# A change to a kernel

A Trainium2 kernel in Tile for eight cores. Each change is traced through the code before it is run; then its result is given, and at the end why.

## The inputs

From the reference program:

~~~python
kernel_name = 'mk_xattn_ffn_d1_seqx_r2_a49de9'
~~~

The reference program's inputs, by name, type and shape, before any split over the cores:

~~~text
x: bfloat16 [2, 2048, 512]
ctx_768: bfloat16 [2, 77, 384]
L0_xattn_Wq: bfloat16 [512, 512]
L0_xattn_Wk: bfloat16 [384, 512]
L0_xattn_Wv: bfloat16 [384, 512]
L0_xattn_Wo: bfloat16 [512, 512]
L0_xattn_bo: bfloat16 [512]
L0_ffn_gate_w: bfloat16 [8, 512]
L0_ffn_w1: bfloat16 [8, 512, 2048]
L0_ffn_w2: bfloat16 [8, 2048, 512]
~~~

## The kernel

This version passes the check below.

~~~python
import numpy as np
import ml_dtypes
import concourse.bass as bass
from concourse import mybir
from concourse.libnrt import (
    PhysicalAddress,
    get_dma_mask_from_physical,
    logical_to_physical_core_id,
    physical_to_logical_core_id,
)
DT = mybir.dt
BF = DT.bfloat16
F32 = DT.float32
I32 = DT.int32
I16 = DT.int16
U32 = DT.uint32
ACT = mybir.ActivationFunctionType
OP = mybir.AluOpType
AX = mybir.AxisListType
ALL8 = ("core_a", "core_b", "hbm")
G = [list(range(8))]
NB, T, D, H, DH, NE, F, NK, CK = 2, 2048, 512, 8, 64, 8, 2048, 77, 384
K = 512
EPS = 1e-5
BIG = 4096.0
STEPS = [2.0**18, 2.0**13, 2.0**8, 2.0**3, 1.0]
def input_shard_spec():
    return {
        "x": (None, ALL8, None),
        "L0_ffn_w1": (ALL8, None, None),
        "L0_ffn_w2": (ALL8, None, None),
    }
def _const_bf():
    p = np.arange(128)
    tri = (p[:, None] < p[None, :]).astype(np.float64) - 1.0
    ones = np.ones((128, 128))
    iota = np.tile(p[None, :].astype(np.float64), (128, 1))
    sel = np.zeros((128, H, NK))
    for h in range(H):
        sel[h, h, :] = -1.0
    vals = np.zeros((128, 16, 2))
    vals[:, :, 0] = np.arange(16)[None, :]
    vals[:, :, 1] = p[:, None]
    parts = [tri, ones, iota, vals.reshape(128, -1)]
    offs = np.cumsum([0] + [q.shape[1] for q in parts])
    bf = ml_dtypes.bfloat16
    return np.eye(128).astype(bf), sel[:8].reshape(8, -1).astype(bf), np.concatenate(parts, 1).astype(bf), [int(o) for o in offs]
def _const_f32():
    rows = []
    for r, s in enumerate(STEPS):
        rows.append(np.arange(32) * s)
    for r, s in enumerate(STEPS):
        rows.append(np.full(32, s))
    rows.append((np.arange(32, dtype=np.int32) * (int(STEPS[0]) << 7)).view(np.float32))
    for r, s in enumerate(STEPS):
        rows.append(np.arange(32) * s - 0.5)
    return np.tile(np.concatenate(rows)[None, :], (128, 1)).astype(np.float32)
def drain(g, n=10**6):
    for _ in range(n):
        if next(g, StopIteration) is StopIteration:
            return False
    return True
def kernel(tc, ins, outs):
    nc = tc.nc
    x, ctx, out = ins["x"], ins["ctx_768"], outs[0]
    id_np, sel_np, cb_np, co = _const_bf()
    cf_np = _const_f32()
    id_d = nc.inline_tensor(id_np, name="idbf")
    sel_d = nc.inline_tensor(sel_np, name="selbf")
    cb_d = nc.inline_tensor(cb_np, name="cbf")
    fold_np = (np.arange(240)[None, :] == 112 + (np.arange(128) % 16)[:, None]).astype(ml_dtypes.bfloat16)
    fold_d = nc.inline_tensor(fold_np, name="foldbf")
    cf_d = nc.inline_tensor(cf_np, name="cf32")
    agd = [nc.dram_tensor(f"agd{b}", [T, D], BF) for b in range(NB)]
    cuts = [[(0, 256), (256, 512)], [(0, 256), (256, 384), (384, 512)]]
    dns = [[nc.dram_tensor(f"dns{b}{h}", [T, c1 - c0], BF) for h, (c0, c1) in enumerate(cuts[b])] for b in range(NB)]
    ET = mybir.EngineType
    with (
        tc.sbuf_pool(name="cst", bufs=1) as cst,
        tc.sbuf_pool(name="wk", bufs=2) as wk,
        tc.psum_pool(name="pb", bufs=5) as pb,
        tc.psum_pool(name="pt", bufs=2) as pt,
        tc.psum_pool(name="ps", bufs=1) as ps,
        tc.manual_schedule(engines={ET.PE, ET.DVE, ET.Activation, ET.Pool, ET.SP}),
    ):
        V_, A_, P_, G_ = nc.vector, nc.scalar, nc.tensor, nc.gpsimd
        identt = cst.tile([128, 128], BF, name="identt")
        selt = cst.tile([128, H * NK], BF, name="selt")
        cb = cst.tile([128, cb_np.shape[1]], BF, name="cb")
        cf = cst.tile([128, cf_np.shape[1]], F32, name="cf")
        xt = cst.tile([128, NB, 2, D], BF, name="xt")
        ctx_t = cst.tile([NK, NB, CK], BF, name="ctx_t")
        wts = cst.tile([128, 16, D], BF, name="wts")
        wq, wkk, wv, wo = wts[:, 0:4], wts[:, 4:7], wts[:, 7:10], wts[:, 10:14]
        bo = cst.tile([128, D], BF, name="bo")
        fold = cst.tile([128, 240], BF, name="fold")
        gw = cst.tile([NE, D], BF, name="gw")
        w1 = cst.tile([128, 4, F], BF, name="w1")
        w2 = cst.tile([128, 16, D], BF, name="w2")
        zt = cst.tile([128, 2, D], BF, name="zt")
        warm = cst.tile([128, 512], BF, name="warm")
        pid = nc.sync.partition_id()
        ident = identt[:]
        tri = cb[:, co[0] : co[1]]
        ones = cb[:, co[1] : co[2]]
        iota = cb[:, co[2] : co[3]]
        vals = cb[:, co[3] : co[4]].rearrange("p (c v) -> p c v", v=2)
        sel = selt[:].rearrange("p (h j) -> p h j", h=H)
        iot = [cf[:, r * 32 : (r + 1) * 32] for r in range(5)]
        first = cf[:, 320:352]
        ioth = [cf[:, 352 + r * 32 : 352 + (r + 1) * 32] for r in range(5)]
        mhalf = cst.tile([128, 2], F32, name="mhalf")
        mxz = cst.tile([128, NB, 2, 128], BF, name="mxz")
        row1 = cst.tile([128, 128], BF, name="row1")
        V_.memset(warm[:], 0.0)
        V_.memset(bo[:], 0.0)
        V_.memset(row1[:], 0.0)
        V_.memset(row1[0:1, :], 1.0)
        V_.memset(mxz[:], 0.0)
        G_.memset(selt[:], 0.0)
        G_.memset(mhalf[:], -0.5)
        kbd = cst.tile([128, NB, 4, 2 * NK], BF, name="kbd")
        v1 = cst.tile([NK, NB, H, DH + 1], BF, name="v1")
        ebase = cst.tile([128, 2, NE], F32, name="ebase")
        G_.memset(kbd[:], 0.0)
        G_.memset(v1[:, :, :, DH : DH + 1], 1.0)
        G_.memset(ebase[:], float(np.e))
        nhalf = cst.tile([128, 128], BF, name="nhalf")
        G_.memset(nhalf[:], -0.5)
        for t in range(2):
            nc.scalar.dma_start(out=xt[:, 0, t], in_=x[0, t * 128 : (t + 1) * 128, :])
        nc.scalar.dma_start(out=identt[:], in_=id_d[:, :])
        nc.sync.dma_start(out=wkk, in_=ins["L0_xattn_Wk"][:, :].rearrange("(t p) f -> p t f", p=128))
        nc.sync.dma_start(out=ctx_t[:], in_=ctx[:, :, :].rearrange("b j c -> j b c"))
        nc.sync.dma_start(out=wq, in_=ins["L0_xattn_Wq"][:, :].rearrange("(t p) f -> p t f", p=128))
        nc.scalar.dma_start(out=selt[0:8], in_=sel_d[:, :])
        nc.sync.dma_start(out=bo[0:1], in_=ins["L0_xattn_bo"][:].unsqueeze(0))
        nc.sync.dma_start(out=wv, in_=ins["L0_xattn_Wv"][:, :].rearrange("(t p) f -> p t f", p=128))
        nc.sync.dma_start(out=gw[:], in_=ins["L0_ffn_gate_w"][:, :])
        nc.sync.dma_start(out=xt[:, 1], in_=x[1].rearrange("(t p) d -> p t d", p=128))
        nc.sync.dma_start(out=wo, in_=ins["L0_xattn_Wo"][:, :].rearrange("(t p) f -> p t f", p=128))
        nc.sync.dma_start(out=cb[:], in_=cb_d[:, :])
        nc.sync.dma_start(out=cf[:], in_=cf_d[:, :])
        for q in range(4):
            nc.sync.dma_start(out=w1[:, q], in_=ins["L0_ffn_w1"][0, q * 128 : (q + 1) * 128, :])
        def warmup(n, pool=None, tag="big"):
            pw = (pool or pb).tile([128, 512], F32, name="pw", tag=tag)
            for _ in range(n):
                P_.matmul(pw[:], lhsT=warm[:, 0:128], rhs=warm[:], start=True, stop=True)
        ctxT = cst.tile([128, 3, NB, NK], BF, name="ctxT")
        def ctx_transposes():
            for b in range(NB):
                p_t = pb.tile([128, 3, 128], BF, name="p_t", tag="big")
                for t in range(3):
                    P_.transpose(p_t[:, t, :NK], ctx_t[:, b, t * 128 : (t + 1) * 128], ident[:NK, :NK])
                A_.copy(ctxT[:, :, b], p_t[:, :, :NK])
        def k_proj():
            for g in range(2):
                pk = (ps if g else pb).tile([128, 2, NB, NK], F32, name="pk", tag="s" if g else "big")
                for i in range(2):
                    for t in range(3):
                        P_.matmul(
                            pk[:, i].rearrange("p b j -> p (b j)"),
                            lhsT=wkk[:, t, (2 * g + i) * 128 : (2 * g + i + 1) * 128],
                            rhs=ctxT[:, t].rearrange("p b j -> p (b j)"),
                            start=t == 0,
                            stop=t == 2,
                        )
                views = [
                    (cp, kbd[lo : lo + 64, :, 2 * g : 2 * g + 2, c : c + NK].rearrange("p b i j -> p i b j"), pk[lo : lo + 64])
                    for cp, lo, c in ((vcp, 0, 0), (acp, 64, NK))
                ]
                for cp, dst, src in views[::-1] if g else views:
                    cp(dst, src)
        def v_proj(b, pool, tag, cp):
            pv = pool.tile([NK, H, DH], F32, name="pv", tag=tag)
            for t in range(3):
                P_.matmul(pv[:].rearrange("p h d -> p (h d)"), lhsT=ctxT[:, t, b], rhs=wv[:, t], start=t == 0, stop=t == 2)
                yield "v"
            cp(v1[:, b, :, 0:DH], pv[:])
        gwT = cst.tile([128, 4, 2, NE], BF, name="gwT")
        gc = cst.tile([NE, 2, D], BF, name="gc")
        gm = cst.tile([NE, 2], F32, name="gm")
        def gate_center():
            A_.activation(gc[:, 1], gw[:], ACT.Copy, accum_out=gm[:, 0:1])
            A_.mul(gm[:, 1:2], gm[:, 0:1], -1.0 / D)
            A_.activation(gc[:, 0], gw[:], ACT.Identity, bias=gm[:, 1:2])
        def gate_low():
            V_.scalar_tensor_tensor(gc[:, 1], gw[:], gm[:, 1:2], gc[:, 0], op0=OP.add, op1=OP.subtract)
        def gw_transposes():
            pg = ps.tile([128, 4, 2, NE], BF, name="pg", tag="s")
            for t in range(4):
                for v in range(2):
                    P_.transpose(pg[:, t, v], gc[:, v, t * 128 : (t + 1) * 128], ident[:NE, :NE])
            A_.copy(gwT[:], pg[:])
        x1 = cst.tile([128, NB, 2, D], F32, name="x1")
        def ln_stats(mv, rs, srcs):
            sts = []
            for src in srcs:
                st = wk.tile([128, 6], F32, name="st", bufs=4)
                V_.bn_stats(st[:], src)
                sts.append(st)
            yield "st"
            for i, st in enumerate(sts):
                V_.bn_aggr(mv[:, i], st[:])
            V_.tensor_scalar(rs, mv[:, :, 1], EPS, None, op0=OP.add)
            G_.tensor_tensor(rs, rs, mhalf[:, : len(sts)], op=OP.pow)
        def transpose_to(dst, src, cp):
            p_t = pt.tile([128, 4, 128], BF, name="p_t4", tag="tr")
            for t in range(4):
                P_.transpose(p_t[:, t], src[:, t * 128 : (t + 1) * 128], ident)
            cp(dst, p_t[:])
        vcp, acp = V_.tensor_copy, A_.copy
        probs, xl2 = {}, {}
        def attention(b):
            pys, sims = [], []
            def residual(t):
                py = pb.tile([128, D], F32, name="py", tag="big")
                P_.matmul(py[:], lhsT=ident, rhs=xt[:, b, t], start=True, stop=False)
                pys.append(py)
            def bias(t):
                P_.matmul(pys[t][:], lhsT=row1[:], rhs=bo[:], start=False, stop=False)
            if b == 0:
                for t in range(2):
                    residual(t)
                yield "py"
            mv = wk.tile([128, 2, 2], F32, name="mv")
            rs = wk.tile([128, 2], F32, name="rs")
            yield from ln_stats(mv[:], rs[:], [xt[:, b, 0], xt[:, b, 1]])
            yield "stats"
            xlT = wk.tile([128, 4, 256], BF, name="xlT")
            xls = []
            for t in range(2):
                xl = wk.tile([128, D], BF, name="xl")
                V_.tensor_scalar(xl[:], xt[:, b, t], mv[:, t, 0:1], rs[:, t : t + 1], op0=OP.subtract, op1=OP.mult)
                xls.append(xl)
            yield "xl"
            for t in range(2) if b == 0 else (1, 0):
                transpose_to(xlT[:, :, t * 128 : (t + 1) * 128], xls[t][:], acp if t == 1 else vcp)
                yield f"xlT{t}"
            yield "xlT"
            nm1 = wk.tile([128, 2], F32, name="nm1")
            V_.tensor_scalar(nm1[:], mv[:, :, 0], -1.0, None, op0=OP.mult)
            qT = wk.tile([128, 4, 256], BF, name="qT")
            mT = wk.tile([128, 256], BF, name="mT")
            mx = mxz[:, b]
            def qproj(i):
                pq = pb.tile([128, 256], F32, name="pq", tag="big")
                for t in range(4):
                    P_.matmul(pq[:], lhsT=wq[:, t, i * 128 : (i + 1) * 128], rhs=xlT[:, t], start=t == 0, stop=t == 3)
                acp(qT[:, i], pq[:])
            def sim(i):
                own = b == 0 and i == 3
                pe_ = (ps if own else pb).tile([NK, 2, 256], F32, name="pe_", tag="s" if own else "big")
                for a in range(2):
                    P_.matmul(pe_[:, a], lhsT=kbd[:, b, i, a * NK : (a + 1) * NK], rhs=qT[:, i], start=a == 0, stop=False)
                sims.append(pe_)
            def rowmax(t, hf):
                psm = pt.tile([128, 4, NK], F32, name="psm", tag="tr")
                for i in range(2):
                    P_.matmul(
                        psm[:, 2 * i : 2 * i + 2].rearrange("p a j -> p (a j)"),
                        lhsT=qT[:, 2 * hf + i, t * 128 : (t + 1) * 128],
                        rhs=kbd[:, b, 2 * hf + i],
                        start=True,
                        stop=True,
                    )
                V_.tensor_reduce(mx[:, t, 4 * hf : 4 * hf + 4], psm[:], axis=AX.X, op=OP.max)
            for i in range(4):
                qproj(i)
                if b == 1:
                    yield f"q{i}"
                elif i == 2:
                    rowmax(0, 0)
            if b == 0:
                rowmax(1, 0)
                sim(0)
                rowmax(0, 1)
                sim(1)
                rowmax(1, 1)
                sim(2)
                yield "mx"
            else:
                yield "q"
                for t in range(2):
                    for hf in range(2):
                        rowmax(t, hf)
                        sim(2 * t + hf)
                        yield f"mx{t}{hf}"
            def max_turn():
                p_m = pt.tile([128, 256], BF, name="p_m", tag="tr")
                for t in range(2):
                    P_.transpose(p_m[:, t * 128 : (t + 1) * 128], mx[:, t], ident)
                acp(mT[:], p_m[:])
            max_turn()
            if b == 0:
                yield "turn"
                sim(3)
            yield "mT"
            eT = []
            for i in range(4):
                for a in range(2):
                    P_.matmul(sims[i][:, a], lhsT=sel[:, 2 * i + a], rhs=mT[:], start=False, stop=a == 1)
                e = wk.tile([NK, 2, 256], BF, name="eT", bufs=4)
                A_.activation(e[:], sims[i][:], ACT.Exp, scale=DH**-0.5)
                eT.append(e)
                yield f"e{i}"
            if b == 1:
                residual(0)
                bias(0)
            yield "exp"
            aT = wk.tile([128, 4, 256], BF, name="aT", bufs=1)
            ats = {}
            def av(i):
                po = pb.tile([128, 2, 2, DH + 1], F32, name="pav", tag="big")
                for t in range(2):
                    for a in range(2):
                        P_.matmul(
                            po[:, t, a], lhsT=eT[i][:, a, t * 128 : (t + 1) * 128], rhs=v1[:, b, 2 * i + a], start=True, stop=True
                        )
                rc = wk.tile([128, 2, 2], F32, name="rc", bufs=4)
                at = wk.tile([128, 2, 2, DH], BF, name="at", bufs=4)
                V_.reciprocal(rc[:], po[:, :, :, DH])
                V_.tensor_tensor(at[:], po[:, :, :, 0:DH], rc[:].unsqueeze(3).to_broadcast([128, 2, 2, DH]), op=OP.mult)
                ats[i] = at
            def turn(i):
                p_t = pt.tile([128, 256], BF, name="p_a", tag="tr")
                for t in range(2):
                    P_.transpose(p_t[:, t * 128 : (t + 1) * 128], ats[i][:, t].rearrange("p a d -> p (a d)"), ident)
                acp(aT[:, i], p_t[:])
            def proj(i):
                for t in range(2):
                    P_.matmul(pys[t][:], lhsT=aT[:, i, t * 128 : (t + 1) * 128], rhs=wo[:, i], start=False, stop=i == 3)
            for i in range(2):
                av(i)
                if b == 0 or i == 1:
                    if b == 1:
                        residual(i)
                    bias(i)
                yield f"av{i}"
            av(2)
            yield "av2"
            turn(0)
            av(3)
            yield "av3"
            turn(1)
            proj(0)
            turn(2)
            yield "aT2"
            proj(1)
            yield "pj1"
            turn(3)
            proj(2)
            yield "aT3"
            proj(3)
            yield "wo"
            if b == 1:
                for t in range(2):
                    acp(x1[:, b, t], pys[t][:])
                yield "x1c"
            src = [x1[:, b, t] if b == 1 else pys[t][:] for t in range(2)]
            xl2[b] = wk.tile([128, 2, D], BF, name="xl2")
            xc = wk.tile([128, 2, D], BF, name="xc", bufs=1)
            mv = wk.tile([128, 2, 2], F32, name="mv2")
            nm = wk.tile([128, 2], F32, name="nm")
            rs = wk.tile([128, 2], F32, name="rs2")
            x2T = wk.tile([128, 4, 256], BF, name="x2T", bufs=1)
            sts = {}
            for t in (1, 0):
                A_.activation(xc[:, 1 - t], src[1 - t], ACT.Identity, bias=nm1[:, 1 - t : 2 - t])
                sts[t] = wk.tile([128, 6], F32, name="st", bufs=4)
                V_.bn_stats(sts[t][:], src[t])
                if b == 0:
                    yield f"st2{t}"
            yield "st2"
            def ln2_scalars():
                for t in (1, 0):
                    V_.bn_aggr(mv[:, t], sts[t][:])
                V_.tensor_scalar(rs[:], mv[:, :, 1], EPS, None, op0=OP.add)
                G_.tensor_tensor(rs[:], rs[:], mhalf[:], op=OP.pow)
                V_.tensor_scalar(nm[:], mv[:, :, 0], -1.0, None, op0=OP.mult)
            ln2_scalars()
            for t in range(2):
                transpose_to(x2T[:, :, t * 128 : (t + 1) * 128], xc[:, t], acp if t == 1 and b == 0 else vcp)
                yield f"x2T{t}"
            yield "x2T"
            psc = ps.tile([128, 2, 2, NE], F32, name="psc", tag="s")
            if b == 0:
                for t in range(2):
                    for i in range(8):
                        P_.matmul(
                            psc[:, t, 0], lhsT=x2T[:, i // 2, t * 128 : (t + 1) * 128], rhs=gwT[:, i // 2, i % 2], start=i == 0, stop=i == 7
                        )
                lg = psc[:, :, 0]
            else:
                for t in range(2):
                    for i in range(4):
                        P_.matmul(
                            psc[:, t].rearrange("p v e -> p (v e)"),
                            lhsT=x2T[:, i, t * 128 : (t + 1) * 128],
                            rhs=gwT[:, i].rearrange("p v e -> p (v e)"),
                            start=i == 0,
                            stop=i == 3,
                        )
                lgs = wk.tile([128, 2, NE], F32, name="lgs")
                lg = lgs[:]
            yield "psc"
            if b == 1:
                A_.copy(lg, psc[:, :, 0])
                V_.tensor_tensor(lg, lg, psc[:, :, 1], op=OP.add)
            def normalize():
                V_.tensor_tensor(nm[:, 1:2], nm[:, 1:2], rs[:, 1:2], op=OP.mult)
                V_.tensor_scalar(xl2[b][:, 0], src[0], nm[:, 0:1], rs[:, 0:1], op0=OP.add, op1=OP.mult)
                A_.activation(xl2[b][:, 1], src[1], ACT.Identity, bias=nm[:, 1:2], scale=rs[:, 1:2])
            if b == 1:
                normalize()
            m8 = wk.tile([128, 2], F32, name="m8")
            s8 = wk.tile([128, 2], F32, name="s8")
            e8 = wk.tile([128, 2, NE], F32, name="e8")
            pp = wk.tile([128, NE, 2], F32, name="pp")
            V_.tensor_reduce(m8[:], lg, axis=AX.X, op=OP.max, negate=True)
            if b == 0:
                V_.tensor_tensor(m8[:], m8[:], rs[:], op=OP.mult)
                for t in range(2):
                    A_.activation(
                        e8[:, t], lg[:, t], ACT.Exp, bias=m8[:, t : t + 1], scale=rs[:, t : t + 1], accum_out=s8[:, t : t + 1]
                    )
            else:
                for t in range(2):
                    V_.tensor_scalar(e8[:, t], lg[:, t], m8[:, t : t + 1], rs[:, t : t + 1], op0=OP.add, op1=OP.mult)
                G_.tensor_tensor(e8[:], ebase[:], e8[:], op=OP.pow)
                V_.tensor_reduce(s8[:], e8[:], axis=AX.X, op=OP.add)
            V_.reciprocal(s8[:], s8[:])
            V_.tensor_tensor(
                pp[:].rearrange("p e t -> p t e"), e8[:], s8[:].unsqueeze(2).to_broadcast([128, 2, NE]), op=OP.mult
            )
            probs[b] = pp
            yield "probs"
            if b == 0:
                normalize()
            for t in range(2 if b == 0 else 0):
                yield f"x1{t}"
                acp(x1[:, b, t], pys[t][:])
            yield "x1"
        V = {b: cst.tile([128, 8, 2], F32, name=f"V{b}") for b in range(NB)}
        def exchange_probs(b):
            with tc.collective(replica_groups=G, shared_outs=[V[b][:]], sems=1) as cc:
                inc = cc.remote_dma_broadcast_einops(V[b][:], probs[b][:], remote_sem=cc.sems[0], rearrange="R p S t -> S p R t")
                cc.wait_inc(cc.sems[0], inc, acquire=[V[b][:]])
        def exchange_rows(b):
            agv = agd[b][:, :].rearrange("(r t p) d -> p r t d", p=128, t=2)
            with tc.collective(replica_groups=G, shared_outs=[agv], sems=1) as cc:
                inc = cc.remote_dma_broadcast_einops(agv, xl2[b][:], remote_sem=cc.sems[0], repeat="R p t d -> S p R t d")
                cc.wait_inc(cc.sems[0], inc, acquire=[agv])
        idx, gate = {}, {}
        def topk(b):
            v = V[b][:].rearrange("p r t -> p (r t)")
            split = b == 0
            cd = 11 if split else 8
            ki = wk.tile([128, 16], I32, name="ki")
            kf = wk.tile([128, 16], F32, name="kf")
            ws = wk.tile([128, 6, 32], F32, name="ws")
            V_.tensor_copy(ws[:, 0:5], cf[:, 160:320].rearrange("p (r c) -> p r c", r=5))
            V_.memset(ws[:, 0, 0:1], 0.0)
            vv = wk.tile([128, 16, 4], BF, name="vv")
            V_.tensor_copy(vv[:, :, 0:2], vals)
            yield "prep"
            V_.tensor_scalar(ki[:], v.bitcast(I32), 7, None, op0=OP.logical_shift_right)
            df = {}
            def differences(r, lo, hi, eng=G_):
                nt = 8 if r == 4 else 32
                if lo == 0:
                    df[r] = wk.tile([128, 16, 32], F32, name=f"df{r}", bufs=1)
                eng.tensor_tensor(
                    df[r][:, lo:hi, :nt],
                    kf[:, lo:hi].unsqueeze(2).to_broadcast([128, hi - lo, nt]),
                    (ioth if split and lo else iot)[r][:, :nt].unsqueeze(1).to_broadcast([128, hi - lo, nt]),
                    op=OP.subtract,
                )
            for r in range(5):
                nt = 8 if r == 4 else 32
                cmp = wk.tile([128, 16, 32], BF, name="cmp")
                signs = split and r > 0
                if r == 0:
                    for c0 in (0, 8):
                        V_.tensor_tensor(
                            cmp[:, c0 : c0 + 8],
                            v[:, c0 : c0 + 8].unsqueeze(2).to_broadcast([128, 8, 32]),
                            first.unsqueeze(1).to_broadcast([128, 8, 32]),
                            op=OP.is_ge,
                        )
                        if c0 == 0:
                            V_.tensor_copy(kf[:], ki[:])
                            differences(1, 0, cd)
                            if not split:
                                differences(1, cd, 16)
                                for r2 in range(2, 5):
                                    differences(r2, 0, 16)
                    if split:
                        differences(1, cd, 16, V_)
                else:
                    for lo, hi in ((0, 6), (6, cd)) if split else ((0, cd),):
                        V_.tensor_scalar(cmp[:, lo:hi, :nt], df[r][:, lo:hi, :nt], ws[:, r, 0:1], None, op0=OP.is_ge)
                    if signs:
                        A_.activation(cmp[:, cd:16, :nt], df[r][:, cd:16, :nt], ACT.Sign, bias=ws[:, r, 0:1], scale=-1.0)
                    else:
                        V_.scalar_tensor_tensor(
                            cmp[:, 0:8, :nt], df[r][:, 8:16, :nt], ws[:, r, 0:1], cmp[:, 0:8, :nt], op0=OP.is_ge, op1=OP.add
                        )
                if r == 0 and not split:
                    V_.tensor_tensor(cmp[:, 0:8], cmp[:, 0:8], cmp[:, 8:16], op=OP.add)
                if r == 0:
                    V_.tensor_copy(vv[:, :, 2], v)
                    V_.tensor_tensor(vv[:, :, 3], v, vv[:, :, 2], op=OP.subtract)
                fold = not split and r in (0, 4)
                if fold:
                    V_.tensor_tensor(cmp[:, 0:4, :nt], cmp[:, 0:4, :nt], cmp[:, 4:8, :nt], op=OP.add)
                yield f"cmp{r}"
                if r == 0 and split:
                    for r2 in range(2, 5):
                        differences(r2, 0, cd)
                        differences(r2, cd, 16)
                pc = ps.tile([128, 32], F32, name="pc", tag="s")
                order = [*range(6), *range(cd, 16), *range(6, cd)] if signs else range(16 if split else 4 if fold else 8)
                for n, j in enumerate(order):
                    P_.matmul(pc[:, :nt], lhsT=nhalf[:] if signs and j >= cd else ones, rhs=cmp[:, j, :nt], start=n == 0, stop=n == len(order) - 1)
                jk = wk.tile([128, 32], F32, name="jk")
                V_.scalar_tensor_tensor(
                    jk[:, :nt],
                    pc[:, :nt],
                    float(K - 64 * (16 - cd) if signs else K),
                    ws[:, r, :nt],
                    op0=OP.is_ge,
                    op1=OP.mult,
                    accum_out=ws[:, r + 1, 0:1],
                )
            th = ws[:, 5, 0:1]
            m = wk.tile([128, 2, 16], BF, name="m")
            V_.tensor_scalar(m[:, 0], kf[:], th, None, op0=OP.is_gt)
            V_.tensor_scalar(m[:, 1], kf[:], th, None, op0=OP.is_equal)
            cs = wk.tile([128, 2, 16], BF, name="cs")
            mf = m[:].rearrange("p a c -> p (a c)")
            V_.tensor_tensor_scan(cs[:].rearrange("p a c -> p (a c)"), ones[:, :32], mf, 0.0, op0=OP.mult, op1=OP.add)
            yield "masks"
            pf = ps.tile([128, 2, 16], F32, name="pf", tag="s")
            pff = pf[:].rearrange("p a c -> p (a c)")
            P_.matmul(pff, lhsT=tri, rhs=mf, start=True, stop=False)
            P_.matmul(pff, lhsT=ones, rhs=cs[:].rearrange("p a c -> p (a c)"), start=False, stop=True)
            s2 = wk.tile([128, 2, 16], F32, name="s2")
            si = wk.tile([128, 16], I16, name="si")
            sp = wk.tile([128, 16], I16, name="sp")
            s_t = wk.tile([128, 16], I16, name="s_t")
            V_.scalar_tensor_tensor(s2[:], pf[:], -BIG, m[:], op0=OP.add, op1=OP.mult)
            V_.scalar_tensor_tensor(si[:], s2[:, 0], BIG, s2[:, 1], op0=OP.add, op1=OP.add)
            V_.tensor_scalar(s_t[:], si[:], 7, None, op0=OP.logical_shift_right)
            V_.tensor_scalar(sp[:], si[:], 127, None, op0=OP.bitwise_and)
            oht = wk.tile([128, 16, 4], BF, name="oht")
            V_.tensor_tensor(
                oht[:],
                iotm[:, 0:4, 0].unsqueeze(1).to_broadcast([128, 16, 4]),
                s_t[:].unsqueeze(2).to_broadcast([128, 16, 4]),
                op=OP.is_equal,
            )
            rh = wk.tile([128, 16, 4, 4], BF, name="rh")
            (G_ if split else V_).tensor_tensor(
                rh[:],
                oht[:].unsqueeze(2).to_broadcast([128, 16, 4, 4]),
                vv[:].unsqueeze(3).to_broadcast([128, 16, 4, 4]),
                op=OP.mult,
            )
            ohp = wk.tile([128, 128, 16], BF, name="ohp", bufs=1)
            for lo, hi in ((0, 8), (8, 12), (12, 16)):
                V_.tensor_tensor(
                    ohp[:, :, lo:hi],
                    iotm[:, :, 0 : hi - lo],
                    sp[:, lo:hi].unsqueeze(1).to_broadcast([128, 128, hi - lo]),
                    op=OP.is_equal,
                )
            yield "ohp"
            po = ps.tile([128, 4, 4], F32, name="po", tag="s")
            for c in range(16):
                P_.matmul(
                    po[:].rearrange("p v t -> p (v t)"),
                    lhsT=ohp[:, :, c],
                    rhs=rh[:, c].rearrange("p v t -> p (v t)"),
                    start=c == 0,
                    stop=c == 15,
                )
            idx[b] = wk.tile([128, 4], U32, name="idx")
            gate[b] = wk.tile([128, 4], F32, name="gate")
            for t in range(4):
                V_.tensor_scalar(
                    idx[b][:, t : t + 1], po[:, 0, t : t + 1], 128.0, po[:, 1, t : t + 1], op0=OP.mult, op1=OP.add
                )
                if b == 0:
                    yield f"idx{t}"
            os_ = wk.tile([128, 4], F32, name="os_")
            V_.tensor_copy(os_[:], po[:, 3])
            V_.tensor_tensor(gate[b][:], po[:, 2], os_[:], op=OP.add)
            yield "idx"
        iotm = cst.tile([128, 128, 8], I16, name="iotm")
        def make_iotm():
            G_.tensor_copy(iotm[:], iota.unsqueeze(2).to_broadcast([128, 128, 8]))
        xinT, xi = {}, {}
        def gather(b, ts=(0, 1, 2, 3)):
            if 0 in ts:
                xinT[b] = wk.tile([128, 4, K], BF, name="xinT")
            for t in ts:
                xi[b, t] = wk.tile([128, D], BF, name="xi", bufs=4)
                G_.indirect_dma_start(
                    out=xi[b, t][:],
                    out_offset=None,
                    in_=agd[b][:, :],
                    in_offset=bass.IndirectOffsetOnAxis(ap=idx[b][:, t : t + 1], axis=0),
                )
        def gather_T(b, t):
            transpose_to(xinT[b][:, :, t * 128 : (t + 1) * 128], xi[b, t][:], vcp)
        def ffn1_tile0(b, hT):
            for g4 in range(4):
                ph = pb.tile([128, 4, 128], F32, name="ph0", tag="big")
                for f in range(4):
                    for t in range(4):
                        P_.matmul(
                            ph[:, f],
                            lhsT=w1[:, t, (g4 * 4 + f) * 128 : (g4 * 4 + f + 1) * 128],
                            rhs=xinT[b][:, t, 0:128],
                            start=t == 0,
                            stop=t == 3,
                        )
                A_.activation(hT[:, g4 * 4 : g4 * 4 + 4, 0:128], ph[:], ACT.Gelu)
                yield "f0"
        def ffn1(b, hT, lo):
            n = K - lo
            for f in range(16):
                ph = pb.tile([128, K], F32, name="ph", tag="big")
                for t in range(4):
                    P_.matmul(ph[:, :n], lhsT=w1[:, t, f * 128 : (f + 1) * 128], rhs=xinT[b][:, t, lo:], start=t == 0, stop=t == 3)
                A_.activation(hT[:, f, lo:], ph[:, :n], ACT.Gelu)
                yield "f1"
        HD = D // 2
        scat = {}
        def scatter(b, h, t, src):
            si = G_.indirect_dma_start(
                out=dns[b][h][:, :],
                out_offset=bass.IndirectOffsetOnAxis(ap=idx[b][:, t : t + 1], axis=0),
                in_=src,
                in_offset=None,
            ).ins
            for o in scat.setdefault((b, h), []):
                tc.declare_no_dep(si, o, reason="an expert's selected tokens are distinct rows")
            scat[b, h].append(si)
        def ffn2(b, hT, h):
            c0, c1 = cuts[b][h]
            for t in range(4):
                ys = wk.tile([128, HD], BF, name="ysh", bufs=8)[:, : c1 - c0]
                p2 = pb.tile([128, c1 - c0], F32, name="p2h", tag="big")
                for f in range(16):
                    P_.matmul(p2[:], lhsT=hT[:, f, t * 128 : (t + 1) * 128], rhs=w2[:, f, c0:c1], start=f == 0, stop=f == 15)
                    if f % 4 == 3:
                        yield "f2"
                if b == 1:
                    A_.activation(ys, p2[:], ACT.Copy, scale=gate[b][:, t : t + 1])
                else:
                    V_.tensor_scalar(ys, p2[:], gate[b][:, t : t + 1], None, op0=OP.mult)
                scatter(b, h, t, ys)
        big = cst.tile([128, 8, 2, D], BF, name="a2")
        ald0 = nc.dram_tensor("ald0", [8, 128, 2, 2, D // 2], BF)
        al0 = ald0[:].rearrange("r p h t d -> p r h t d")
        al1 = wts[:].rearrange("p (r t) d -> p r t d", t=2)
        bigf = big[:].rearrange("p r t d -> p (r t d)")
        a2 = [
            [bigf[:, 16 * c0 : 16 * c1].rearrange("p (r t d) -> p r t d", r=8, t=2) for c0, c1 in cuts[b]] for b in range(NB)
        ]
        fin = cst.tile([128, 2 * D], BF, name="finh")
        fin0 = fin[:].rearrange("p (h t d) -> p h t d", h=2, t=2)
        fin1 = fin[:].rearrange("p (t d) -> p t d", t=2)
        def send_dense(cc, sems, b, h, split, done=None):
            dv = dns[b][h][:, :].rearrange("(s t p) d -> s t p d", s=8, t=2)
            if split:
                for sem, (t, q) in zip(sems, split):
                    inc = cc.remote_dma_broadcast_einops(
                        a2[b][h][q, :, t], dv[:, t, q], remote_sem=sem, local_sem=done, rearrange="R S p d -> S p R d"
                    )
                for sem, (t, q) in zip(sems, split):
                    cc.wait_inc(sem, inc, acquire=[a2[b][h][q, :, t]])
            else:
                inc = cc.remote_dma_broadcast_einops(
                    a2[b][h],
                    dns[b][h][:, :],
                    remote_sem=sems[0],
                    local_sem=done,
                    rearrange="R (S t p) d -> S p R t d",
                    sizes={"S": 8, "t": 2, "p": 128},
                )
                cc.wait_inc(sems[0], inc, acquire=[a2[b][h]])
        def send_rank0(cc, parts, done, arrivals=(), finished=(), own=True):
            for arm in tc.SwitchCoreId([ET.Pool], n=128):
                first = arm.logical - arm.logical % 8
                phys = [logical_to_physical_core_id(first + r, arm.node_id_4, trn_type="TRN2") for r in range(8)]
                pa = PhysicalAddress.from_phys(phys[0], node_id=arm.node_id_4)
                legal = [get_dma_mask_from_physical(p, phys[0]) for p in phys]
                fewest = min(bin(m).count("1") for m in legal)
                common = legal[0]
                for m in legal:
                    common &= m
                same = bin(common).count("1") == fewest
                masks = [m & ~common if same and m & ~common else m for m in legal]
                count = [bin(m).count("1") for m in masks]
                r = arm.logical % 8
                if not own:
                    count[0] = 0
                for sem, dst, src in parts if count[r] else ():
                    cc.remote_dma(
                        dst(r),
                        src,
                        remote_sem=sem,
                        local_sem=done,
                        pid=pa.pnc,
                        routing_id=pa.rid,
                        dma_engine_mask=masks[r],
                    )
                for n, src in finished if count[r] else ():
                    cc.wait_inc(done, n * count[r], acquire_for_writing=[src])
                for sem, n, acq in arrivals if r == 0 else ():
                    cc.wait_inc(sem, n * sum(count), acquire=[acq])
        def reduce_tree(b, h, ts):
            v = a2[b][h]
            for n in (4, 2, 1):
                V_.tensor_tensor(v[:, 0:n, ts], v[:, 0:n, ts], v[:, n : 2 * n, ts], op=OP.add)
            dst = fin1[:, ts, slice(*cuts[b][h])] if b == 1 else fin0[:, h, ts]
            V_.tensor_tensor(dst, v[:, 0, ts], x1[:, b, ts, slice(*cuts[b][h])], op=OP.add)
        c0, c1 = cuts[1][2]
        stacked = bigf[:, 16 * c0 : 16 * c1].rearrange("p (t g d) -> p t g d", t=2, g=8)
        def send_stacked(cc, sems, split, done):
            dv = dns[1][2][:, :].rearrange("(s t g p) d -> s t g p d", s=8, t=2, g=8)
            for sem, (t, q) in zip(sems, split):
                gs = slice(q.start // 16, q.stop // 16)
                inc = cc.remote_dma_broadcast_einops(
                    stacked[:, t, gs], dv[:, t, gs], remote_sem=sem, local_sem=done, rearrange="R S g p d -> S (R p) g d"
                )
            for sem, (t, q) in zip(sems, split):
                gs = slice(q.start // 16, q.stop // 16)
                cc.wait_inc(sem, inc, acquire=[stacked[:, t, gs]])
        def reduce_pe(t, q):
            pr = pb.tile([128, c1 - c0], F32, name="pr", tag="big")
            gs = range(q.start // 16, q.stop // 16)
            for g in gs:
                P_.matmul(pr[:], lhsT=fold[:, 112 - 16 * g : 240 - 16 * g], rhs=stacked[:, t, g], start=g == gs[0], stop=g == gs[-1])
            V_.tensor_tensor(fin1[q, t, c0:c1], pr[q], x1[q, 1, t, c0:c1], op=OP.add)
        every = slice(0, 128)
        low, high = slice(0, 64), slice(64, 128)
        def write_out(b, h, ts, last=None):
            ov = out[b].rearrange("(r t p) d -> p r t d", r=8, t=2)
            c = slice(cuts[b][h][0], cuts[b][last or h][1])
            with tc.If(pid == 0):
                for t, q in ts:
                    nc.sync.dma_start(out=ov[q, :, t, c], in_=al1[q, :, t, c] if b == 1 else al0[:, :, h, t])
        def until(g, name):
            for s in g:
                if s == name:
                    return
        a0, a1 = attention(0), attention(1)
        warmup(7)
        until(a0, "py")
        warmup(2)
        until(a0, "xl")
        ctx_transposes()
        until(a0, "xlT")
        k_proj()
        until(a0, "mx")
        gate_center()
        v0g = v_proj(0, pt, "tr", acp)
        drain(v0g, 2)
        until(a0, "turn")
        drain(v0g)
        until(a0, "mT")
        until(a1, "st")
        gate_low()
        until(a1, "stats")
        until(a0, "av3")
        until(a1, "xl")
        t0 = topk(0)
        until(t0, "prep")
        until(a0, "st21")
        until(a1, "xlT1")
        v1g = v_proj(1, pb, "big", acp)
        drain(v1g, 3)
        until(a0, "st2")
        gw_transposes()
        until(a0, "x2T0")
        until(a0, "x2T")
        warmup(1)
        until(a1, "xlT0")
        drain(v1g)
        until(a1, "xlT")
        until(a0, "psc")
        warmup(1)
        until(a0, "probs")
        make_iotm()
        G_.memset(zt[:], 0.0)
        exchange_probs(0)
        until(a1, "q")
        until(a0, "x10")
        until(t0, "cmp0")
        exchange_rows(0)
        until(t0, "cmp1")
        until(a1, "mx00")
        warmup(1, pt, "tr")
        until(a0, "x11")
        until(t0, "cmp2")
        until(a1, "mx01")
        warmup(1, pt, "tr")
        until(a0, "x1")
        until(t0, "cmp3")
        until(a1, "mx10")
        warmup(1, pt, "tr")
        until(t0, "cmp4")
        until(a1, "mx11")
        warmup(1, pt, "tr")
        until(t0, "masks")
        until(a1, "mT")
        until(t0, "ohp")
        until(a1, "exp")
        until(a1, "av0")
        until(t0, "idx0")
        gather(0, (0,))
        for t in range(1, 4):
            until(a1, f"av{t}")
            until(t0, f"idx{t}")
            gather(0, (t,))
        G_.memset(w2[:, :, 0:1], 0.0)
        nc.sync.dma_start(out=fold[:], in_=fold_d[:, :])
        for q in range(4):
            nc.sync.dma_start(out=w2[:, q * 4 : (q + 1) * 4], in_=ins["L0_ffn_w2"][0, q * 512 : (q + 1) * 512, :].rearrange("(t p) d -> p t d", p=128))
        until(a1, "aT3")
        until(t0, "idx")
        hT0 = wk.tile([128, 16, K], BF, name="hT")
        gather_T(0, 0)
        until(a1, "x1c")
        until(a1, "st2")
        f0 = ffn1_tile0(0, hT0)
        drain(f0, 1)
        gather_T(0, 1)
        drain(f0, 1)
        until(a1, "x2T0")
        gather_T(0, 2)
        drain(f0, 1)
        until(a1, "x2T")
        gather_T(0, 3)
        drain(f0)
        def zero(b):
            V_.memset(zt[:, b, 0:1], 0.0)
            for h, (c0, c1) in enumerate(cuts[b]):
                w = c1 - c0
                nc.sync.dma_start(
                    out=dns[b][h][:, :].rearrange("(p s) d -> p (s d)", p=128).rearrange("p (s d) -> p s d", d=D),
                    in_=zt[:, b].unsqueeze(1).to_broadcast([128, 16 * w // D, D]),
                )
        def other():
            yield 0.7
            until(a1, "x1")
            exchange_probs(1)
            t1 = topk(1)
            until(t1, "cmp0")
            exchange_rows(1)
            zero(0)
            yield 8.6
            waits = {"masks": 0.9, "ohp": 2.7}
            for nm in t1:
                yield waits.get(nm, 1.3)
            gather(1)
            clock["gathered"] = True
            yield 4.6
            for t in range(4):
                gather_T(1, t)
                yield 0.5
            zero(1)
        o = other()
        clock = {"now": 0.0, "due": next(o), "gathered": False}
        def drive(f, unit, n=10**6, until_gathered=False):
            while n and not (until_gathered and clock["gathered"]) and drain(f, 1):
                n -= 1
                clock["now"] += unit
                while clock["now"] >= clock["due"]:
                    clock["due"] = clock["now"] + next(o, 1e9)
        drive(ffn1(0, hT0, 128), 0.79)
        hT1 = wk.tile([128, 16, K], BF, name="hT")
        with tc.collective(replica_groups=G, shared_outs=[big[:], ald0[:]], sems=5) as cc:
            s = cc.sems
            def p2p(h, sem, **kw):
                send_rank0(cc, [(sem, lambda r: al0[:, r, h], fin0[:, h])], s[1], arrivals=[(sem, 1, al0[:, :, h])], **kw)
            drive(ffn2(0, hT0, 0), 0.525)
            f = ffn2(0, hT0, 1)
            drive(f, 0.525, 13)
            send_dense(cc, s[0:1], 0, 0, False)
            drive(f, 0.525)
            drain(o)
            send_dense(cc, s[2:3], 0, 1, False)
            f = ffn1(1, hT1, 0)
            reduce_tree(0, 0, 0)
            reduce_tree(0, 0, 1)
            p2p(0, s[3])
            write_out(0, 0, ((0, every), (1, every)))
            reduce_tree(0, 1, 0)
            reduce_tree(0, 1, 1)
            p2p(1, s[4], finished=[(2, fin[:])])
            write_out(0, 1, ((0, every), (1, every)))
            drain(f)
            drain(ffn2(1, hT1, 0))
        with tc.collective(replica_groups=G, shared_outs=[big[:], wts[:]], sems=16) as cc:
            s = cc.sems
            both = slice(0, 2)
            def part(h, t, sem, q=every):
                c = slice(*cuts[1][h])
                return sem, lambda r: al1[q, r, t, c], fin1[q, t, c]
            def landed(h, t, sem, n=1, q=every):
                return sem, n, al1[q, 1:, t, slice(*cuts[1][h])]
            f = ffn2(1, hT1, 1)
            drain(f, 12)
            send_dense(cc, s[0:2], 1, 0, ((0, every), (1, every)), done=s[2])
            drain(f)
            f = ffn2(1, hT1, 2)
            drain(f, 9)
            reduce_tree(1, 0, 0)
            send_rank0(cc, [part(0, 0, s[3])], s[4], own=False)
            drain(f, 4)
            send_dense(cc, s[5:6], 1, 1, False, done=s[2])
            drain(f)
            reduce_tree(1, 0, 1)
            send_rank0(cc, [part(0, 1, s[3])], s[4], [landed(0, both, s[3], 2)], own=False)
            acp(al1[:, 0, :, 0:256], fin1[:, :, 0:256])
            reduce_tree(1, 1, both)
            send_rank0(cc, [part(1, t, s[6]) for t in range(2)], s[4], [landed(1, both, s[6], 2)], own=False)
            acp(al1[:, 0, :, 256:384], fin1[:, :, 256:384])
            pieces = ((0, slice(0, 32)), (0, slice(32, 64)), (0, high), (1, every))
            send_stacked(cc, s[7:11], pieces, s[2])
            write_out(1, 0, ((1, every), (0, every)))
            warmup(18)
            for t, q in pieces:
                reduce_pe(t, q)
                acp(al1[q, 0, t, 384:512], fin1[q, t, 384:512])
            last = (*pieces[:3], (1, low), (1, high))
            send_rank0(
                cc,
                [part(2, t, s[11 + i], q) for i, (t, q) in enumerate(last)],
                s[4],
                [landed(2, t, s[11 + i], 1, q) for i, (t, q) in enumerate(last)],
                [(9, fin[:])],
                own=False,
            )
            write_out(1, 1, last, 2)
            cc.wait_inc(
                s[2],
                7 * G_.remote_dma_broadcast_local_sem_inc,
                acquire_for_writing=[d[:, :] for d in dns[1]],
                block_collective=True,
            )
~~~

## The check

Each version is built for the chip and then run in the instruction-level simulator with its race detector on. The run must end, and the outputs must be finite and agree with the reference within bounds. A version can fail by a data race, a semaphore race, a deadlock, NaN or inf, wrong values, a read of memory that it has not written, or a refusal by the build. The simulator fills memory that was never written with NaN and refuses most reads of bytes that still belong to an earlier tile. Tile gives a tile its slot at its first write; tiles of one tag take their slots in the order in which the code first writes them, while other ready work may be reordered; a deadlock over slots is found when the kernel is built. The race detector takes semaphore waits and drains, with what follows from them, as order. Queue order serves between TensorE's matmuls and transposes, except in the row-tile case below; on another engine it does not order a compute instruction's write after an earlier compute instruction's read, whatever the distance. It also counts as data races, when nothing orders them, two engines on one PSUM bank and 32-partition quadrant, reads included; two matmuls from different row tiles of one tiling mode into one bank and quadrant; and two Pool instructions in which different Q7 cores both read or both write the same 16 partitions, the cores being counted from each operand's start partition. A wait on an engine's compute instruction covers its earlier compute instructions. Most reads of SBUF or PSUM bytes last written under another tensor's name are refused, padding included.

## Change 1, to the kernel above

~~~diff
--- before.py
+++ after.py
@@ -713,7 +713,7 @@
                     cc.remote_dma(
                         dst(r),
                         src,
-                        remote_sem=sem,
+                        remote_sem=sem[r // 4] if isinstance(sem, tuple) else sem,
                         local_sem=done,
                         pid=pa.pnc,
                         routing_id=pa.rid,
@@ -722,7 +722,7 @@
                 for n, src in finished if count[r] else ():
                     cc.wait_inc(done, n * count[r], acquire_for_writing=[src])
                 for sem, n, acq in arrivals if r == 0 else ():
-                    cc.wait_inc(sem, n * sum(count), acquire=[acq])
+                    cc.wait_inc(sem, n(count) if callable(n) else n * sum(count), acquire=[acq])
         def reduce_tree(b, h, ts):
             v = a2[b][h]
             for n in (4, 2, 1):
@@ -749,12 +749,12 @@
             V_.tensor_tensor(fin1[q, t, c0:c1], pr[q], x1[q, 1, t, c0:c1], op=OP.add)
         every = slice(0, 128)
         low, high = slice(0, 64), slice(64, 128)
-        def write_out(b, h, ts, last=None):
+        def write_out(b, h, ts, last=None, rs=slice(0, 8)):
             ov = out[b].rearrange("(r t p) d -> p r t d", r=8, t=2)
             c = slice(cuts[b][h][0], cuts[b][last or h][1])
             with tc.If(pid == 0):
                 for t, q in ts:
-                    nc.sync.dma_start(out=ov[q, :, t, c], in_=al1[q, :, t, c] if b == 1 else al0[:, :, h, t])
+                    nc.sync.dma_start(out=ov[q, rs, t, c], in_=al1[q, rs, t, c] if b == 1 else al0[:, :, h, t])
         def until(g, name):
             for s in g:
                 if s == name:
@@ -907,7 +907,7 @@
             write_out(0, 1, ((0, every), (1, every)))
             drain(f)
             drain(ffn2(1, hT1, 0))
-        with tc.collective(replica_groups=G, shared_outs=[big[:], wts[:]], sems=16) as cc:
+        with tc.collective(replica_groups=G, shared_outs=[big[:], wts[:]], sems=17) as cc:
             s = cc.sems
             both = slice(0, 2)
             def part(h, t, sem, q=every):
@@ -922,19 +922,33 @@
             f = ffn2(1, hT1, 2)
             drain(f, 9)
             reduce_tree(1, 0, 0)
-            send_rank0(cc, [part(0, 0, s[3])], s[4], own=False)
+            c0_ = slice(*cuts[1][0])
+            near, far = slice(0, 4), slice(4, 8)
+            send_rank0(
+                cc,
+                [part(0, 0, (s[16], s[3]))],
+                s[4],
+                [(s[16], lambda n: sum(n[1:4]), al1[:, 1:4, 0, c0_])],
+                own=False,
+            )
+            acp(al1[:, 0, 0, 0:256], fin1[:, 0, 0:256])
+            write_out(1, 0, ((0, every),), rs=near)
             drain(f, 4)
             send_dense(cc, s[5:6], 1, 1, False, done=s[2])
             drain(f)
             reduce_tree(1, 0, 1)
-            send_rank0(cc, [part(0, 1, s[3])], s[4], [landed(0, both, s[3], 2)], own=False)
-            acp(al1[:, 0, :, 0:256], fin1[:, :, 0:256])
+            send_rank0(cc, [part(0, 1, s[3])], s[4], [
+                (s[3], lambda n: sum(n[4:]) + sum(n), al1[:, 4:, 0, c0_]),
+                (s[3], lambda n: sum(n[4:]) + sum(n), al1[:, 1:, 1, c0_]),
+            ], own=False)
+            acp(al1[:, 0, 1, 0:256], fin1[:, 1, 0:256])
             reduce_tree(1, 1, both)
             send_rank0(cc, [part(1, t, s[6]) for t in range(2)], s[4], [landed(1, both, s[6], 2)], own=False)
             acp(al1[:, 0, :, 256:384], fin1[:, :, 256:384])
             pieces = ((0, slice(0, 32)), (0, slice(32, 64)), (0, high), (1, every))
             send_stacked(cc, s[7:11], pieces, s[2])
-            write_out(1, 0, ((1, every), (0, every)))
+            write_out(1, 0, ((1, every),))
+            write_out(1, 0, ((0, every),), rs=far)
             warmup(18)
             for t, q in pieces:
                 reduce_pe(t, q)
~~~

### Trace

1. The diff, hunk by hunk.
- `send_rank0`, `remote_dma`: `remote_sem` may be a pair indexed by `r // 4`.
- `send_rank0`, `arrivals`: the wait amount may be a function of the list `count`.
- `write_out`: a new parameter `rs` slices the rank axis of `ov` and `al1` when `b == 1`.
- Last collective: `sems` goes from 16 to 17, adding `s[16]`.
- After `reduce_tree(1, 0, 0)`: ranks 1 to 3 signal `s[16]` and ranks 4 to 7 signal `s[3]`. Rank 0 waits on `s[16]`, an `acp` fills `al1[:, 0, 0, 0:256]`, and `write_out` of t=0 runs for ranks 0 to 3.
- After `reduce_tree(1, 0, 1)`: there are two waits on `s[3]`, and an `acp` of t=1 only.
- Later `write_out(1, 0, ...)`: t=1 for all ranks, then t=0 for ranks 4 to 7.

2. The pair index. `remote_sem=sem[r // 4] if isinstance(sem, tuple) else sem` with `(s[16], s[3])`: r=1 and r=3 give 0, so `s[16]`; r=4 and r=7 give 1, so `s[3]`. For r=0, `own=False` sets `count[0] = 0`, so the loop `for sem, dst, src in parts if count[r] else ()` is empty. Calls that pass a plain semaphore keep the old path. The destination `al1[q, r, t, c]` is unchanged.

3. Does the near wait count exactly what arrives? The function is `lambda n: sum(n[1:4])`, called as `n(count)`. With, say, two engines per mask, `count` is [0,2,2,2,2,2,2,2] and the wait is for 6. Ranks 1 to 3 each send one part to `s[16]`, which is 6 in the same units that the old `n * sum(count)` used. No other line names `s[16]`, so only those increments can meet the wait, and all three pieces must be in. `callable(n)` is false for integers, so `landed` entries still multiply.

4. The amount on `s[3]`. It receives far pieces of t=0, `sum(n[4:])` = 8, then t=1 pieces of all seven senders, `sum(n)` = 14, because `part(0, 1, s[3])` passes a plain semaphore. The total is 22, and both entries ask for 22. A rank's t=1 piece could come before another's t=0 piece, but no subset reaches 22. A mix-up of increments is therefore excluded.

5. Two waits on one semaphore with the same amount:
`(s[3], lambda n: sum(n[4:]) + sum(n), al1[:, 4:, 0, c0_])` and the same for `al1[:, 1:, 1, c0_]`. If `wait_inc` means "the value has reached this amount in this collective", the second is met at once. If it means "this much more than the last wait", or if it takes the amount off the semaphore, the second asks for another 22 that nobody sends, and rank 0's Pool stops for ever.
Which lines decide? The passing code waits once per semaphore in a collective: `(9, fin[:])` on `s[4]` is a single wait for 1+1+2+5 = 9 parts, and `7 * G_.remote_dma_broadcast_local_sem_inc` on `s[2]` is a single wait for 2+1+4 broadcasts. Neither meaning is contradicted by those totals.
One hint exists. Given `finished`, `send_rank0` emits `wait_inc(done, n * count[r], ...)` in every arm of `SwitchCoreId` where `count[r]` is not 0, and those arms share one `done`. A plain running total kept while the code is written would grow from arm to arm and break the passing kernel. That leaves an absolute threshold, a total kept per arm, or a consuming wait. The body of `wait_inc` is left out, so this stays an open risk.

6. Who writes what the early output reads? `write_out(1, 0, ((0, every),), rs=near)` reads `al1[:, 0:4, 0, 0:256]`. Rank slot 0 is filled by `acp(al1[:, 0, 0, 0:256], fin1[:, 0, 0:256])`, and `fin1` t=0 columns 0 to 255 come from `reduce_tree(1, 0, 0)` just above. Slots 1 to 3 come from the remote DMAs, acquired by `al1[:, 1:4, 0, c0_]`. All four slots are covered before the SP read. `ov[q, rs, t, c]` and `al1[q, rs, t, c]` have equal shape [128, 4, 256].

7. Can a write meet that read? Later arrivals land in `al1[:, 4:, 0, 0:256]`, `al1[:, :, 1, 0:256]`, and columns 256 and up; none touches ranks 0 to 3, t=0, columns 0 to 255. The later `acp` calls write t=1 columns 0 to 255, then columns 256 to 383, then 384 to 511. These are disjoint bytes, so the early DMA has no writer against it. `fin1` t=0 columns 0 to 255 is read by the send and by `acp`; two reads do not conflict. `fin` is not rewritten there.

8. Old users of those bytes. `al1` is a view of `wts`, whose weights were read by attention's matmuls long before. The collective names `shared_outs=[..., wts[:]]`, and part(0,0) already left every rank at this spot before the change, so the remote writes are no earlier. The only local write that moves up is the `acp`, on slot row 0, formerly `wq`; its local readers are tracked.

9. Does moving rank 0's wait earlier close a cycle? Rank 0's Pool now waits on `s[16]` before the remaining scatters and before `send_dense(cc, s[5:6], 1, 1, ...)`. Ranks 1 to 3 reach their send after `reduce_tree(1, 0, 0)`, which needs only the dense broadcast of h=0. Rank 0 issued its own share of that broadcast in `send_dense(cc, s[0:2], 1, 0, ...)` earlier. Their sends need nothing that rank 0's Pool issues later. Rank 0 is delayed, and then goes on.

10. Neighbours on other engines. On ACT the new `acp` sits inside the third `ffn2`, ahead of later `A_.activation(ys, ...)`; it needs only the DVE reduction, and the DVE adds need only the h=0 arrival. On SP the new `If` holds one DMA waiting for Pool and ACT; no Pool instruction ahead of it waits for that DMA. PE keeps its bank order, since no PSUM tile is added.

11. Is the output complete? For columns 0 to 255: t=0 ranks 0 to 3 go early, t=1 all ranks later, and t=0 ranks 4 to 7 through `rs=far`. The far read is covered by the wait on `al1[:, 4:, 0, c0_]`, the t=1 read by `al1[:, 1:, 1, c0_]` and the `acp` of t=1. Each element is written once. The other `write_out` calls use the default `rs`.

12. Names and resources. `c0_` does not rebind `c0`, which `reduce_pe` reads. `near` and `far` are new. `s[16]` is valid with `sems=17`; the Trainium skill's big-picture page gives 256 hardware semaphores per NeuronCore, and one more is small, though the builder's own reserve is not printed. No SBUF or PSUM is added.

13. Weighing. Counts, coverage, order and bytes all close. The riskiest new access is the early SP read of `al1[:, 0:4, 0, 0:256]`, closed by `(s[16], lambda n: sum(n[1:4]), al1[:, 1:4, 0, c0_])` together with the `acp`. What is not closed is the repeated wait on `s[3]`: under a relative or consuming `wait_inc`, rank 0 would hang there. The amounts written by the change are consistent with an absolute threshold, and nothing printed contradicts that. The version is expected to pass, with a hang as the main alternative.

Verdict before the run: it passes the check (chance of passing: 62 in 100).

### Result

The version deadlocked.

~~~text
concourse.bass_interp.DeadlockException: Deadlock detected!
 Core 0 deadlocked waiting for Sem96 (barrier_Pool_Activation_PE_DVE_SP_gather), sem=3 is_ge 4 in instruction I-6973
 Core 0 deadlocked waiting for Sem105 (collective_4_88), sem=104 is_ge 192 in instruction I-7828
~~~

## Trying a fix

Step 5's running-total case fits: the two `s[3]` entries add up, so the wait asks for more than arrives. Core 0's arm, with 88 real arrivals, stops at 104. One announcement must acquire both regions. No other slot is announced twice.

~~~diff
--- before.py
+++ after.py
@@ -723,5 +723,5 @@
                     cc.wait_inc(done, n * count[r], acquire_for_writing=[src])
                 for sem, n, acq in arrivals if r == 0 else ():
-                    cc.wait_inc(sem, n(count) if callable(n) else n * sum(count), acquire=[acq])
+                    cc.wait_inc(sem, n(count) if callable(n) else n * sum(count), acquire=acq if isinstance(acq, list) else [acq])
         def reduce_tree(b, h, ts):
             v = a2[b][h]
@@ -939,6 +939,5 @@
             reduce_tree(1, 0, 1)
             send_rank0(cc, [part(0, 1, s[3])], s[4], [
-                (s[3], lambda n: sum(n[4:]) + sum(n), al1[:, 4:, 0, c0_]),
-                (s[3], lambda n: sum(n[4:]) + sum(n), al1[:, 1:, 1, c0_]),
+                (s[3], lambda n: sum(n[4:]) + sum(n), [al1[:, 4:, 0, c0_], al1[:, 1:, 1, c0_]]),
             ], own=False)
             acp(al1[:, 0, 1, 0:256], fin1[:, 1, 0:256])
~~~

The far t=0 and t=1 increments are now announced once, so the real arrivals plus the join's padding reach the largest arm's total. Both regions stay acquired, and the near slots stay out, so the early output read meets no new claim. `acquire_for_writing` already takes several buffers in the printed code. What remains is a fault that the deadlock hid, around the early conditional output or `s[16]`; the slot otherwise follows the passing pattern, so a pass is likelier. Chance of passing: 77 in 100.

The patched version passed the check.

The run confirms that one announcement for both buffers removes the deadlock; the patched version was not run on a chip. It cures the fault, gives up no part of the change, and adds no order beyond the amount that the change already asked for. The 88 rests on left-out masks, and the pass does not test it. The case is step 5's "total kept per arm". No other printed place needs mending.

## Why change 1 failed

`cc.wait_inc` declares a gain, so two declarations on one semaphore add up within an arm; neither is a threshold. The replaced line `landed(0, both, s[3], 2)` shows the rule in use: two sends, and one announcement whose buffer covered both. That single entry protected these lines before the change. A chip would hang as well (not run): the Trainium skill's hang page names unsatisfiable semaphore waits as a cause.

The trace in hindsight. Step 5 found the repeated wait and posed the right question. Its argument that a plain running total "would grow from arm to arm and break the passing kernel" holds, and it left three meanings open. Step 13 then went wrong by leaning to an absolute threshold. Step 5 had itself listed a total kept per arm, which fits the passing code equally and hangs here. Step 13's claim that the counts "all close" is false for `s[3]`.

The printed code points to a gain. `inc = cc.remote_dma_broadcast_einops(...)` returns what one broadcast by all cores adds to a receiver's semaphore, and `cc.wait_inc(sem, inc, ...)` passes that amount on.

Steps 5, 9 and 13 also assumed that such a wait stops Pool, and step 10's DMA "waiting for Pool and ACT" rests on the same assumption: that DMA waits for the count on `s[16]` itself and for ACT. By default `wait_inc` executes nothing; later accesses of the acquired buffers wait, so it does not itself delay rank 0's Pool at `s[16]`.

Step 4 counted the arriving parts correctly, eleven in all, but not the two announcements against them. The trace's two engines per part were only an example. Step 8's "every rank" is wrong in one point that changes nothing here: with `own=False` rank 0 sends no part.

To carry over. When a change adds a second `wait_inc` on one semaphore in a collective, add up the amounts announced along each arm and compare the sum with the increments that this arm's core receives. An amount that covers two buffers is to be announced only once, for instance with both in `acquire=`.
